# Recommendation tower: embedding gather, pairwise Gram features, normalised projection and MLP

A Trainium2 kernel in raw Bass, and a series of changes to it. Each change is traced through the code, then its result is given.

The kernel handles 512 samples as four groups of 128, and each group is 13 pairs of gathered embedding tiles, run through one software-pipelined loop of 78 steps. GpSimd gathers rows into `emb`; the tensor engine transposes, projects and combines them in the rotating PSUM buffers `TU` and `PY`, and forms per-sample Gram products in `PZ`. The Scalar engine takes squares, square roots and PSUM copies, the Vector engine applies the normalisations, and sync-queue DMAs stack the Gram entries into `zn`, `zr` and `zx`. The flat layer and the three MLP layers of each group follow in the single bank `PF`, placed by the step count `since`. Cross-engine dependencies are ordered by explicit semaphore waits; the loads, the gathers and the setup use fixed targets, and most waits in the loop use a target that grows with the group, pair or quarter.

## The inputs

The reference program's inputs, by name, type and shape:

~~~text
r_dense_t: float32 [512, 256]
ids: int32 [512, 26]
tbl_0: float32 [1250, 64]
tbl_1: float32 [12500, 64]
tbl_2: float32 [12500, 64]
tbl_3: float32 [1250, 64]
tbl_4: float32 [12500, 64]
tbl_5: float32 [1250, 64]
tbl_6: float32 [1250, 64]
tbl_7: float32 [1000, 64]
tbl_8: float32 [1250, 64]
tbl_9: float32 [1250, 64]
tbl_10: float32 [1000, 64]
tbl_11: float32 [1250, 64]
tbl_12: float32 [1250, 64]
tbl_13: float32 [1000, 64]
tbl_14: float32 [1000, 64]
tbl_15: float32 [125000, 64]
tbl_16: float32 [125000, 64]
tbl_17: float32 [1000, 64]
tbl_18: float32 [12500, 64]
tbl_19: float32 [1250, 64]
tbl_20: float32 [1250, 64]
tbl_21: float32 [1000, 64]
tbl_22: float32 [125000, 64]
tbl_23: float32 [12500, 64]
tbl_24: float32 [12500, 64]
tbl_25: float32 [1000, 64]
W_top1: float32 [768, 512]
b_top1: float32 [512]
W_top2: float32 [512, 256]
b_top2: float32 [256]
W_top3: float32 [256, 1]
L0_rec_Wd: float32 [128, 256]
L0_rec_gd: float32 [128]
L0_rec_bd: float32 [128]
L0_rec_Ws: float32 [128, 64]
L0_rec_gs: float32 [128]
L0_rec_bs: float32 [128]
L0_rec_Wsi: float32 [32, 26]
L0_rec_gsi: float32 [32]
L0_rec_bsi: float32 [32]
L0_rec_Wl: float32 [512, 528]
L0_rec_gl: float32 [512]
L0_rec_bl: float32 [512]
~~~

## The kernel

This version passes the check below.

~~~python
from contextlib import ExitStack
import numpy as np
import concourse.bass as bass
from concourse import mybir
ALU = mybir.AluOpType
ACT = mybir.ActivationFunctionType
AX_X = mybir.AxisListType.X
F32 = mybir.dt.float32
BF16 = mybir.dt.bfloat16
I32 = mybir.dt.int32
P = 128
EPS = 1e-5
B = 512
NF = 26
D = 64
E = 128
PR = 32
DENSE = 256
OUT = 512
KEPT = 384
H1 = 512
H2 = 256
GROUP = 128
NG = B // GROUP
TILES = GROUP * NF // P
PAIRS = TILES // 2
HALF = TILES // 2
QS = 16
QUARTERS = GROUP // QS
ITEMS = PR + 2
SLOTS = QS // 2
NZ = GROUP // 2
KC = PR // 8
ROW_ONE, ROW_S, ROW_XS = 32, 64, 96
ROWS_X = ROW_XS + 1
def span(tile):
    k = tile % HALF
    return P * k // NF, (P * k + P - 1) // NF
SPANS = [span(k)[1] - span(k)[0] + 1 for k in range(HALF)]
AT = [sum(SPANS[:k]) for k in range(HALF)]
NSPAN = sum(SPANS)
def pieces(tile):
    lo, hi = span(tile)
    base = (tile // HALF) * (HALF * P // NF)
    out = []
    for q in range(QUARTERS):
        a, b = max(base + lo, QS * q), min(base + hi, QS * q + QS - 1)
        if a <= b:
            out.append((q, (a - QS * q) * PR, (b - a + 1) * PR, (AT[tile % HALF] + a - base - lo) * PR))
    return out
LAST_PAIR = [((QS * NF * (q + 1) - 1) // P) // 2 for q in range(QUARTERS)]
FIRST_TILE = [QS * NF * q // P for q in range(QUARTERS)]
STEPS = NG * PAIRS
T_AHEAD, U_AHEAD = 3, 2
NORM_LAG, GRAM_LAG, COPY_LAG = 1, 2, 3
def due(step, lag):
    g, j = divmod(step - lag, PAIRS)
    return [(g, q) for q in range(QUARTERS) if LAST_PAIR[q] == j and 0 <= g < NG]
def gram_entry(p, k):
    i, c = p % PR, 4 * k + p // PR
    return None if i == c else (i, c) if i > c else (PR - 1 - i, PR - 1 - c)
STACKING = 16 * 2 * (2 * 4 + 2)
NTU, NPY = 3, 3
def wait_if_any(eng, semaphore, value):
    if value > 0:
        eng.wait_ge(semaphore, value)
def dlrm_tower(nc, t):
    ctx = ExitStack()
    with ctx:
        def sb(name, shape, dt=F32):
            return ctx.enter_context(nc.sbuf_tensor(name, shape, dt))
        def pb(name, shape):
            return ctx.enter_context(nc.psum_tensor(name, shape, F32))
        def sem(name):
            return ctx.enter_context(nc.semaphore(name))
        index_parts = sb("index_parts", [P, NG * TILES + HALF], I32)
        ids, bases = index_parts[:, 0:NG * TILES], index_parts[:, NG * TILES:]
        rows_at = sb("rows_at", [P, NG * TILES // HALF, HALF], I32)
        emb = sb("emb", [P, NG * TILES, D])
        embT = sb("embT", [P, PAIRS, P])
        proj = sb("proj", [P, PAIRS, 2, E])
        junk = sb("junk", [P, 2, E])
        u_ms = sb("u_ms", [P, PAIRS, 2])
        u_sd = sb("u_sd", [P, PAIRS, 2])
        u_r = sb("u_r", [P, PAIRS, 2])
        ysq = sb("ysq", [P, 2, QS, PR])
        y_ms = sb("y_ms", [P, QUARTERS, QS])
        y_sd = sb("y_sd", [P, QUARTERS, QS])
        y_r = sb("y_r", [P, QUARTERS, QS])
        T = sb("T", [P, GROUP, ITEMS])
        gram = sb("gram", [2 * PR, 2, ITEMS, NZ])
        zn = sb("zn", [P, KC, 2, NZ])
        zr = sb("zr", [P, KC, 2, NZ])
        zx = sb("zx", [P, 2, NZ])
        f_bn = sb("f_bn", [P, 6])
        f_mv = sb("f_mv", [P, 2])
        f_sd = sb("f_sd", [P, 1])
        f_r = sb("f_r", [P, 1])
        znorm = sb("znorm", [P, KEPT])
        zT = sb("zT", [P, KEPT // P, GROUP])
        h1 = sb("h1", [P, H1 // P, GROUP])
        h2 = sb("h2", [P, H2 // P, GROUP])
        y_row = sb("y_row", [1, B])
        wbd = sb("wbd", [P, NSPAN, PR])
        proj_w = sb("proj_w", [P, P + 2 * E])
        ident = proj_w[:, 0:P]
        wsT = proj_w[:, P:].rearrange("p (t e) -> p t e", t=2)
        comb_w = sb("comb_w", [P, HALF * PR + NSPAN + E + 2])
        wsi_rows = comb_w[:, 0:HALF * PR].rearrange("p (k c) -> p k c", c=PR)
        in_span = comb_w[:, HALF * PR:HALF * PR + NSPAN]
        gs_b = comb_w[:, HALF * PR + NSPAN:HALF * PR + NSPAN + E]
        gdbd = comb_w[:, HALF * PR + NSPAN + E:]
        wsi_m = sb("wsi_m", [P, HALF])
        ws_m = sb("ws_m", [P, 2])
        bias9 = sb("bias9", [9, E + PR])
        sel9 = sb("sel9", [9, 3, E + PR])
        part = sb("part", [9, 3, E + PR], BF16)
        rest = sb("rest", [9, 2, E + PR])
        chosen = sb("chosen", [9, 3, E + PR])
        acc9 = sb("acc9", [9, E + PR])
        bias_l = sb("bias_l", [9, E], BF16)
        bias_r = sb("bias_r", [9, QS, PR], BF16)
        wdT = sb("wdT", [P, DENSE // P, E])
        wd_m = sb("wd_m", [P, DENSE // P])
        denseT = sb("denseT", [P, DENSE // P, B])
        xsq = sb("xsq", [P, NG, E])
        x_ms = sb("x_ms", [P, NG])
        x_sd = sb("x_sd", [P, NG])
        x_r = sb("x_r", [P, NG])
        x_rows = sb("x_rows", [P, NG, E])
        xT = sb("xT", [P, B])
        xs = sb("xs", [P, NG, 2, NZ])
        wl = sb("wl", [P, KC, OUT])
        wlx = sb("wlx", [PR, OUT])
        wl5 = sb("wl5", [P, OUT])
        gb = sb("gb", [P, 4, KC])
        gg = sb("gg", [P, 4, KC])
        sel = sb("sel", [P, 2, KC, PR])
        fold = sb("fold", [P, KC, ROWS_X])
        fold_b = sb("fold_b", [P, KC, PR])
        foldx = sb("foldx", [PR, ROWS_X])
        gbsi = sb("gbsi", [PR, 2])
        mask = sb("mask", [P, KC], I32)
        glbl = sb("glbl", [P, 2, KEPT // P])
        w1 = sb("w1", [P, (KEPT + DENSE) // P, H1])
        b1 = sb("b1", [P, H1 // P])
        w2 = sb("w2", [P, H1 // P, H2])
        b2 = sb("b2", [P, H2 // P])
        w3 = sb("w3", [P, H2 // P])
        ones = sb("ones", [P, 9])
        eps = sb("eps", [P, 1])
        warm = sb("warm", [P, 1])
        TU = [pb(f"tu{i}", [P, 512]) for i in range(NTU)]
        PY = [pb(f"py{i}", [P, QS, PR]) for i in range(NPY)]
        PZ = pb("pz", [P, 512])
        PZv = PZ[:, 0:SLOTS * ITEMS].rearrange("p (b c) -> p b c", c=ITEMS)
        PF = pb("pf", [P, 512])
        l_ids = sem("l_ids")
        l_proj = sem("l_proj")
        l_comb = sem("l_comb")
        l_nine = sem("l_nine")
        l_dense = sem("l_dense")
        l_late = sem("l_late")
        rows_ready = sem("rows_ready")
        gathered = [sem(f"gathered{pair}") for pair in range(STEPS)]
        consts_ready = sem("consts_ready")
        t_done = sem("t_done")
        u_done = sem("u_done")
        y_done = sem("y_done")
        z_done = sem("z_done")
        f_done = sem("f_done")
        tz_done = sem("tz_done")
        m1_done = sem("m1_done")
        m2_done = sem("m2_done")
        m3_done = sem("m3_done")
        x_done = sem("x_done")
        sc_done = sem("sc_done")
        sc_ready = sem("sc_ready")
        xs_done = sem("xs_done")
        xt_done = sem("xt_done")
        w5_done = sem("w5_done")
        embT_ready = sem("embT_ready")
        u_ms_ready = sem("u_ms_ready")
        u_sd_ready = sem("u_sd_ready")
        ysq_ready = sem("ysq_ready")
        y_sd_ready = sem("y_sd_ready")
        xcol_ready = sem("xcol_ready")
        gram_ready = sem("gram_ready")
        f_sd_ready = sem("f_sd_ready")
        zT_ready = sem("zT_ready")
        h1_ready = sem("h1_ready")
        h2_ready = sem("h2_ready")
        y_ready = sem("y_ready")
        x_ms_ready = sem("x_ms_ready")
        xT_ready = sem("xT_ready")
        x_sd_ready = sem("x_sd_ready")
        xs_ready = sem("xs_ready")
        zx_xs_ready = sem("zx_xs_ready")
        wl5_ready = sem("wl5_ready")
        dve_setup = sem("dve_setup")
        wsT_ready = sem("wsT_ready")
        wbd_ready = sem("wbd_ready")
        wsi_ready = sem("wsi_ready")
        wd_ready = sem("wd_ready")
        bias_ready = sem("bias_ready")
        x_r_ready = sem("x_r_ready")
        x_rows_ready = sem("x_rows_ready")
        wl_ready = sem("wl_ready")
        fold_ready = sem("fold_ready")
        u_r_ready = sem("u_r_ready")
        proj_ready = sem("proj_ready")
        y_ms_ready = sem("y_ms_ready")
        y_r_ready = sem("y_r_ready")
        T_ready = sem("T_ready")
        f_bn_ready = sem("f_bn_ready")
        f_mv_ready = sem("f_mv_ready")
        f_r_ready = sem("f_r_ready")
        znorm_ready = sem("znorm_ready")
        stacked = sem("stacked")
        turned = sem("turned")
        merged = sem("merged")
        stored = sem("stored")
        block = ctx.enter_context(nc.Block())
        @block.sync
        def _(sp):
            sp.dma_start(index_parts[:, :], t["index_parts"]).then_inc(l_ids, 16)
            sp.dma_start(proj_w[:, :], t["proj_w"]).then_inc(l_proj, 16)
            sp.dma_start(bias9[:, 0:E], t["bs"].partition_broadcast(9)).then_inc(l_nine, 16)
            sp.dma_start(sel9[:, :, :], t["sel9"]).then_inc(l_nine, 16)
            sp.wait_ge(gathered[0], 32)
            for dst, src in ((wl, "wl"), (wlx, "wlx"), (gb, "gb"), (sel, "sel"), (gbsi, "gbsi"), (mask, "mask"),
                             (glbl, "glbl"), (w1, "w1"), (b1, "b1"), (w2, "w2"), (b2, "b2"), (w3, "w3")):
                sp.dma_start(dst[tuple(slice(None) for _ in dst.shape)], t[src]).then_inc(l_late, 16)
            def stack(g, samples):
                sp.wait_ge(gram_ready, g * QUARTERS + samples.stop // SLOTS)
                wait_if_any(sp, f_done, g)
                for h in range(2):
                    of = gram[PR * h:PR * h + PR, g % 2, :, samples]
                    for r in range(4):
                        sp.dma_start(zn[PR * r:PR * r + PR, :, h, samples], of[:, r:PR // 2:4, :]).then_inc(stacked, 16)
                        sp.dma_start(zr[PR * r:PR * r + PR, :, h, samples],
                                     of[:, PR - 1 - r:PR // 2 - 1:-4, :]).then_inc(stacked, 16)
                    sp.dma_start(zx[0:PR, h, samples], of[:, PR, :]).then_inc(stacked, 16)
                    sp.dma_start(zx[ROW_S:ROW_S + PR, h, samples], of[:, PR + 1, :]).then_inc(stacked, 16)
            sp.wait_ge(consts_ready, 7)
            for g in range(NG):
                stack(g, slice(0, NZ))
            sp.wait_ge(y_ready, NG)
            sp.dma_start(t["out"].rearrange("b one -> one b"), y_row[:, :]).then_inc(stored, 16)
            sp.wait_ge(stored, 16)
        @block.gpsimd
        def _(pool):
            pool.memset(eps[:, :], EPS).then_inc(consts_ready, 1)
            pool.memset(ones[:, :], 1.0).then_inc(consts_ready, 1)
            pool.wait_ge(l_ids, 16)
            def gather(tiles):
                for k in tiles:
                    pool.indirect_dma_start(
                        emb[:, k, :], None, t["tables"],
                        bass.IndirectOffsetOnAxis(ap=rows_at[:, k // HALF, k % HALF:k % HALF + 1], axis=0),
                    ).then_inc(gathered[k // 2], 16)
            pool.tensor_tensor(rows_at[:, :, :], ids.rearrange("p (h k) -> p h k", k=HALF),
                               bases.unsqueeze(1).to_broadcast([P, NG * TILES // HALF, HALF]),
                               ALU.add).then_inc(rows_ready, 1)
            pool.wait_ge(rows_ready, 1)
            gather(range(HALF))
            pool.memset(T[:, :, PR + 1:PR + 2], 1.0).then_inc(consts_ready, 1)
            pool.memset(fold[:, :, :], 0.0).then_inc(consts_ready, 1)
            pool.memset(foldx[:, :], 0.0).then_inc(consts_ready, 1)
            pool.memset(zx[:, :, :], 0.0).then_inc(consts_ready, 1)
            pool.wait_ge(consts_ready, 6)
            pool.memset(zx[ROW_ONE:ROW_ONE + 1, :, :], 1.0).then_inc(consts_ready, 1)
            pool.wait_ge(consts_ready, 7)
            gather(range(HALF, NG * TILES))
        @block.tensor
        def _(pe):
            def transposes(g, j):
                pe.wait_ge(gathered[g * PAIRS + j], 32)
                wait_if_any(pe, proj_ready, g * PAIRS + j + 1 - NTU)
                pe.transpose(TU[(PAIRS * g + j) % NTU][:, 0:P], emb[:, g * TILES + 2 * j:g * TILES + 2 * j + 2, :].rearrange("p t d -> p (t d)"),
                             ident).then_inc(t_done, 1)
            def project(g, j):
                pe.wait_ge(embT_ready, g * PAIRS + j + 1)
                pe.matmul(TU[(PAIRS * g + j) % NTU][:, P:P + 2 * E], embT[:, j, :], proj_w[:, P:],
                          start=True, stop=True).then_inc(u_done, 1)
            def combine(g, j):
                pe.wait_ge(proj_ready, g * PAIRS + j + 1)
                for tile in (2 * j, 2 * j + 1):
                    if g == 0 and tile < HALF:
                        pe.wait_ge(wbd_ready, tile + 1)
                    for q, col, n, at in pieces(tile):
                        if tile == FIRST_TILE[q]:
                            wait_if_any(pe, T_ready, g * QUARTERS + q + 1 - NPY)
                            pe.matmul(PY[(QUARTERS * g + q) % NPY][:, :, :].rearrange("p b c -> p (b c)"), bias_l[:, :],
                                      bias_r[:, :, :].rearrange("p b c -> p (b c)"),
                                      start=True, stop=False, skip_group_check=True)
                        mm = pe.matmul(PY[(QUARTERS * g + q) % NPY][:, :, :].rearrange("p b c -> p (b c)")[:, col:col + n],
                                       proj[:, j, tile % 2, :],
                                       wbd[:, :, :].rearrange("p b c -> p (b c)")[:, at:at + n],
                                       start=False, stop=col + n == QS * PR, skip_group_check=True)
                mm.then_inc(y_done, 1)
            def gram_products(g, q):
                pe.wait_ge(T_ready, g * QUARTERS + q + 1)
                if q == 0:
                    pe.wait_ge(xcol_ready, g + 1)
                wait_if_any(pe, gram_ready, g * QUARTERS + q)
                for s in range(QS):
                    h, b = s % 2, s // 2
                    of = T[:, QS * q + s, 0:ITEMS]
                    mm = pe.matmul(PZ[PR * h:PR * h + PR, ITEMS * b:ITEMS * (b + 1)], of[:, 0:PR], of,
                                   start=True, stop=True)
                mm.then_inc(z_done, 1)
            def flat_layer(g, chunks):
                for k in chunks:
                    if k == 0:
                        pe.wait_ge(merged, g + 1)
                        pe.wait_ge(zx_xs_ready, g + 1)
                        wait_if_any(pe, y_ready, g)
                        if g == 0:
                            pe.wait_ge(wl5_ready, 1)
                            pe.wait_ge(wl_ready, KC)
                    if k < KC:
                        mm = pe.matmul(PF[:, :], zn[:, k, :, :].rearrange("p h b -> p (h b)"), wl[:, k, :],
                                       start=(k == 0), stop=False)
                    else:
                        pe.matmul(PF[:, :], zx[0:ROWS_X, :, :].rearrange("p h b -> p (h b)"), wl5[0:ROWS_X, :],
                                  start=False, stop=True).then_inc(f_done, 1)
            def z_transposes(g):
                pe.wait_ge(znorm_ready, g + 1)
                for c in range(KEPT // P):
                    mm = pe.transpose(PF[:, P * c:P * c + P], znorm[:, P * c:P * c + P], ident)
                mm.then_inc(tz_done, 1)
            def mlp1(g, columns):
                pe.wait_ge(zT_ready, g + 1)
                for m in columns:
                    for n, c in enumerate((3, 4, 0, 1, 2)):
                        rhs = zT[:, c, :] if c < 3 else denseT[:, c - 3, bass.ds(g * GROUP, GROUP)]
                        mm = pe.matmul(PF[:, P * m:P * m + P], w1[:, c, P * m:P * m + P], rhs,
                                       start=(n == 0), stop=(n == 4))
                mm.then_inc(m1_done, 1)
            def mlp2(g):
                pe.wait_ge(h1_ready, g + 1)
                for m in range(H2 // P):
                    for c in range(H1 // P):
                        mm = pe.matmul(PF[:, P * m:P * m + P], w2[:, c, P * m:P * m + P], h1[:, c, :],
                                       start=(c == 0), stop=(c == H1 // P - 1))
                mm.then_inc(m2_done, 1)
            def mlp3(g):
                pe.wait_ge(h2_ready, g + 1)
                for c in range(H2 // P):
                    mm = pe.matmul(PF[0:1, 0:GROUP], w3[:, c:c + 1], h2[:, c, :],
                                   start=(c == 0), stop=(c == H2 // P - 1))
                mm.then_inc(m3_done, 1)
            def last_layers(g, since):
                if since == 8:
                    flat_layer(g, (0, 1))
                if since == 9:
                    flat_layer(g, (2, 3))
                if since == 10:
                    flat_layer(g, (4,))
                if since == 12:
                    z_transposes(g)
                if since == 14:
                    mlp1(g, (0, 1))
                if since == 15:
                    mlp1(g, (2, 3))
                if since == 17:
                    mlp2(g)
                if since == 19:
                    mlp3(g)
            def bias_sums():
                pe.wait_ge(wsi_ready, 1)
                pe.matmul(PZ[0:9, 0:PR], ones[0:NF, :], wsi_rows[0:NF, 0, :], start=True, stop=True).then_inc(sc_done, 1)
            def x_projected():
                pe.wait_ge(wd_ready, 1)
                pe.wait_ge(l_dense, 32)
                for g in range(NG):
                    for c in range(DENSE // P):
                        mm = pe.matmul(PF[:, E * g:E * g + E], denseT[:, c, GROUP * g:GROUP * (g + 1)], wdT[:, c, :],
                                       start=(c == 0), stop=(c == DENSE // P - 1))
                mm.then_inc(x_done, 1)
            def x_transposes():
                pe.wait_ge(x_rows_ready, 1)
                for g in range(NG):
                    mm = pe.transpose(PF[:, GROUP * g:GROUP * (g + 1)], x_rows[:, g, :], ident)
                mm.then_inc(xt_done, 1)
            def x_sums():
                pe.wait_ge(xT_ready, 1)
                pe.matmul(PF[0:1, :], ones[:, 0:1], xT[:, :], start=True, stop=True).then_inc(xs_done, 1)
            def folded_weights():
                pe.wait_ge(fold_ready, 1)
                pe.wait_ge(xs_ready, 1)
                for k in range(KC):
                    pe.matmul(PF[0:ROWS_X, :], fold[:, k, :], wl[:, k, :], start=(k == 0), stop=False)
                pe.matmul(PF[0:ROWS_X, :], foldx[:, :], wlx[:, :], start=False, stop=True).then_inc(w5_done, 1)
            pe.wait_ge(consts_ready, 2)
            pe.wait_ge(l_proj, 16)
            bias_sums()
            transposes(0, 0)
            pe.wait_ge(wsT_ready, 1)
            project(0, 0)
            x_projected()
            transposes(0, 1)
            project(0, 1)
            pe.wait_ge(bias_ready, 1)
            for pair in range(2, T_AHEAD):
                transposes(0, pair)
            for step in range(STEPS + 2 * PAIRS):
                g, j = divmod(step, PAIRS)
                if step < STEPS:
                    combine(g, j)
                if step + U_AHEAD < STEPS:
                    project(*divmod(step + U_AHEAD, PAIRS))
                if step + T_AHEAD < STEPS:
                    transposes(*divmod(step + T_AHEAD, PAIRS))
                if step == 0:
                    x_transposes()
                if step == 3:
                    x_sums()
                if step == 8:
                    folded_weights()
                for group, quarter in due(step, GRAM_LAG):
                    gram_products(group, quarter)
                for group in range(NG):
                    last_layers(group, step - PAIRS * (group + 1))
        @block.scalar
        def _(act):
            act.dma_start(comb_w[:, :], t["comb_w"]).then_inc(l_comb, 16)
            act.dma_start(wdT[:, :, :], t["wdT"]).then_inc(l_dense, 16)
            act.dma_start(denseT[:, :, :], t["denseT"]).then_inc(l_dense, 16)
            def embT_copy(g, j):
                act.wait_ge(t_done, g * PAIRS + j + 1)
                act.activation(embT[:, j, :], TU[(PAIRS * g + j) % NTU][:, 0:P], ACT.Copy).then_inc(embT_ready, 1)
            def u_spread(g, j):
                act.wait_ge(u_done, g * PAIRS + j + 1)
                for i in range(2):
                    a = act.activation(junk[:, i, :], TU[(PAIRS * g + j) % NTU][:, P + E * i:P + E * (i + 1)], ACT.Square,
                                       scale=float(E) ** -0.5, accum_out=u_ms[:, j, i:i + 1])
                a.then_inc(u_ms_ready, 1)
                act.wait_ge(u_ms_ready, g * PAIRS + j + 1)
                act.activation(u_sd[:, j, :], u_ms[:, j, :], ACT.Sqrt, bias=eps[:, :]).then_inc(u_sd_ready, 1)
            def y_square(g, q):
                act.wait_ge(y_done, g * PAIRS + LAST_PAIR[q] + 1)
                act.activation(ysq[:, q % 2, :, :], PY[(QUARTERS * g + q) % NPY][:, :, :], ACT.Square,
                               scale=float(PR) ** -0.5).then_inc(ysq_ready, 1)
            def y_spread(g, q):
                act.wait_ge(y_ms_ready, g * QUARTERS + q + 1)
                act.activation(y_sd[:, q, :], y_ms[:, q, :], ACT.Sqrt, bias=eps[:, :]).then_inc(y_sd_ready, 1)
            def gram_copy(g, q):
                act.wait_ge(z_done, g * QUARTERS + q + 1)
                wait_if_any(act, stacked, STACKING * (g - 1))
                act.activation(gram[:, g % 2, :, SLOTS * q:SLOTS * (q + 1)], PZv[0:2 * PR].rearrange("p b c -> p c b"),
                               ACT.Copy).then_inc(gram_ready, 1)
            def x_columns(g):
                wait_if_any(act, z_done, g * QUARTERS)
                act.activation(T[:, :, PR], xT[:, bass.ds(g * GROUP, GROUP)], ACT.Copy).then_inc(xcol_ready, 1)
            def last_layers(g, since):
                if since == 3:
                    wait_if_any(act, f_done, g)
                    act.activation(zx[ROW_XS:ROW_XS + 1, :, :].rearrange("p h b -> p (h b)"),
                                   xs[ROW_XS:ROW_XS + 1, g, :, :].rearrange("p h b -> p (h b)"),
                                   ACT.Copy).then_inc(zx_xs_ready, 1)
                if since == 11:
                    act.wait_ge(f_mv_ready, g + 1)
                    act.activation(f_sd[:, :], f_mv[:, 1:2], ACT.Sqrt, bias=eps[:, :]).then_inc(f_sd_ready, 1)
                if since == 12:
                    act.wait_ge(tz_done, g + 1)
                    for c in range(KEPT // P):
                        a = act.activation(zT[:, c, :].rearrange("p (b h) -> p h b", h=2),
                                           PF[:, P * c:P * c + P].rearrange("p (h b) -> p h b", h=2),
                                           ACT.Identity, scale=glbl[:, 0, c:c + 1], bias=glbl[:, 1, c:c + 1])
                    a.then_inc(zT_ready, 1)
                if since == 15:
                    act.wait_ge(m1_done, 2 * g + 2)
                    for m in range(H1 // P):
                        a = act.activation(h1[:, m, :], PF[:, P * m:P * m + P], ACT.Relu, bias=b1[:, m:m + 1])
                    a.then_inc(h1_ready, 1)
                if since == 18:
                    act.wait_ge(m2_done, g + 1)
                    for m in range(H2 // P):
                        a = act.activation(h2[:, m, :], PF[:, P * m:P * m + P], ACT.Relu, bias=b2[:, m:m + 1])
                    a.then_inc(h2_ready, 1)
                if since == 20:
                    act.wait_ge(m3_done, g + 1)
                    act.activation(y_row[0:1, bass.ds(g * GROUP, GROUP)], PF[0:1, 0:GROUP],
                                   ACT.Copy).then_inc(y_ready, 1)
            def x_spread():
                act.wait_ge(x_done, 1)
                for g in range(NG):
                    a = act.activation(xsq[:, g, :], PF[:, E * g:E * g + E], ACT.Square, scale=float(E) ** -0.5,
                                       accum_out=x_ms[:, g:g + 1])
                a.then_inc(x_ms_ready, 1)
                act.wait_ge(x_ms_ready, 1)
                act.activation(x_sd[:, :], x_ms[:, :], ACT.Sqrt, bias=eps[:, :]).then_inc(x_sd_ready, 1)
            def x_scaled():
                act.wait_ge(xt_done, 1)
                act.activation(xT[:, :], PF[:, :], ACT.Identity, scale=gdbd[:, 0:1],
                               bias=gdbd[:, 1:2]).then_inc(xT_ready, 1)
            act.wait_ge(consts_ready, 2)
            act.activation(warm[:, :], eps[:, :], ACT.Sqrt)
            act.wait_ge(l_comb, 16)
            embT_copy(0, 0)
            u_spread(0, 0)
            embT_copy(0, 1)
            x_spread()
            u_spread(0, 1)
            for pair in range(2, T_AHEAD):
                embT_copy(0, pair)
            for step in range(STEPS + 2 * PAIRS):
                g, j = divmod(step, PAIRS)
                if step == PAIRS:
                    act.wait_ge(l_late, 16 * 12)
                    act.wait_ge(consts_ready, 7)
                for group, quarter in due(step, COPY_LAG):
                    gram_copy(group, quarter)
                for group, quarter in due(step, 0):
                    y_square(group, quarter)
                if step + U_AHEAD < STEPS:
                    u_spread(*divmod(step + U_AHEAD, PAIRS))
                if step + T_AHEAD < STEPS:
                    embT_copy(*divmod(step + T_AHEAD, PAIRS))
                for group, quarter in due(step, 0):
                    y_spread(group, quarter)
                if step == 1:
                    x_scaled()
                if j == 2 and step < STEPS:
                    x_columns(g)
                if step == 4:
                    act.wait_ge(xs_done, 1)
                    act.activation(xs[ROW_XS:ROW_XS + 1, :, :, :].rearrange("p g h b -> p g b h"),
                                   PF[0:1, :].rearrange("p (g b h) -> p g b h", g=NG, h=2),
                                   ACT.Copy).then_inc(xs_ready, 1)
                if step == 10:
                    act.wait_ge(w5_done, 1)
                    act.activation(wl5[0:ROWS_X, :], PF[0:ROWS_X, :], ACT.Copy).then_inc(wl5_ready, 1)
                for group in range(NG):
                    last_layers(group, step - PAIRS * (group + 1))
        @block.vector
        def _(dve):
            steps = [0]
            def chain(ins):
                steps[0] += 1
                ins.then_inc(dve_setup, 1)
                dve.wait_ge(dve_setup, steps[0])
            def centre(w, m, n):
                chain(dve.tensor_reduce(m, w, AX_X, ALU.add))
                chain(dve.tensor_scalar(m, m, -1.0 / n, None, ALU.mult))
                bc = m.unsqueeze(2).to_broadcast([*w.shape]) if len(w.shape) == 3 else m.to_broadcast([*w.shape])
                return dve.tensor_tensor(w, w, bc, ALU.add)
            def bias_parts():
                dve.wait_ge(l_nine, 32)
                dve.wait_ge(sc_done, 1)
                chain(dve.tensor_copy(bias9[:, E:], PZ[0:9, 0:PR]))
                chain(dve.tensor_copy(part[:, 0, :], bias9[:, :]))
                chain(dve.tensor_tensor(rest[:, 0, :], bias9[:, :], part[:, 0, :], ALU.subtract))
                chain(dve.tensor_copy(part[:, 1, :], rest[:, 0, :]))
                chain(dve.tensor_tensor(rest[:, 1, :], rest[:, 0, :], part[:, 1, :], ALU.subtract))
                chain(dve.tensor_copy(part[:, 2, :], rest[:, 1, :]))
                chain(dve.tensor_tensor(chosen[:, :, :], part[:, :, :], sel9[:, :, :], ALU.mult))
                chain(dve.tensor_reduce(acc9[:, :], chosen[:, :, :].rearrange("p i w -> p w i"), AX_X, ALU.add))
                chain(dve.tensor_copy(bias_l[:, :], acc9[:, 0:E]))
                dve.tensor_copy(bias_r[:, :, :], acc9[:, E:].unsqueeze(1).to_broadcast([9, QS, PR])).then_inc(bias_ready, 1)
            def place(k):
                n = SPANS[k]
                dve.tensor_tensor(wbd[:, AT[k]:AT[k] + n, :], wsi_rows[:, k, :].unsqueeze(1).to_broadcast([P, n, PR]),
                                  in_span[:, AT[k]:AT[k] + n].unsqueeze(2).to_broadcast([P, n, PR]),
                                  ALU.mult).then_inc(wbd_ready, 1)
            def x_normalised():
                dve.wait_ge(x_sd_ready, 1)
                dve.reciprocal(x_r[:, :], x_sd[:, :]).then_inc(x_r_ready, 1)
                dve.wait_ge(x_r_ready, 1)
                dve.tensor_tensor(x_rows[:, :, :], PF[:, :].rearrange("p (g e) -> p g e", e=E),
                                  x_r[:, :].unsqueeze(2).to_broadcast([P, NG, E]), ALU.mult).then_inc(x_rows_ready, 1)
            def fold_weights():
                dve.wait_ge(l_late, 16 * 12)
                dve.wait_ge(consts_ready, 7)
                ga, gB, ba, bB = (gb[:, i, :] for i in range(4))
                chain(dve.tensor_tensor(gg[:, 0, :], ga, gB, ALU.mult))
                chain(dve.tensor_tensor(gg[:, 1, :], ga, bB, ALU.mult))
                chain(dve.tensor_tensor(gg[:, 2, :], gB, ba, ALU.mult))
                chain(dve.tensor_tensor(gg[:, 3, :], ba, bB, ALU.mult))
                chain(dve.tensor_tensor(fold_b[:, :, :], sel[:, 1, :, :],
                                        gg[:, 2, :].unsqueeze(2).to_broadcast([P, KC, PR]), ALU.mult))
                to = fold[:, :, ROW_S:ROW_S + PR]
                chain(dve.tensor_tensor(to, sel[:, 0, :, :], gg[:, 1, :].unsqueeze(2).to_broadcast([P, KC, PR]), ALU.mult))
                chain(dve.tensor_tensor(to, to, fold_b[:, :, :], ALU.add))
                chain(dve.tensor_scalar(fold[:, :, ROW_ONE:ROW_ONE + 1], gg[:, 3, :].unsqueeze(2), float(E), None,
                                        ALU.mult))
                chain(dve.tensor_scalar(foldx[:, 0:PR], ident[0:PR, 0:PR], gbsi[:, 0:1], None, ALU.mult))
                dve.tensor_copy(foldx[:, ROW_XS:ROW_XS + 1], gbsi[:, 1:2]).then_inc(fold_ready, 1)
            def scale_wl(k):
                dve.wait_ge(w5_done, 1)
                dve.tensor_scalar(wl[:, k, :], wl[:, k, :], gg[:, 0, k:k + 1], None, ALU.mult).then_inc(wl_ready, 1)
            def project(g, j):
                dve.wait_ge(u_sd_ready, g * PAIRS + j + 1)
                dve.reciprocal(u_r[:, j, :], u_sd[:, j, :]).then_inc(u_r_ready, 1)
                dve.wait_ge(u_r_ready, g * PAIRS + j + 1)
                for i in range(2):
                    a = dve.scalar_tensor_tensor(out=proj[:, j, i, :], in0=TU[(PAIRS * g + j) % NTU][:, P + E * i:P + E * (i + 1)],
                                                 scalar=u_r[:, j, i:i + 1], in1=gs_b,
                                                 op0=ALU.mult, op1=ALU.mult)
                a.then_inc(proj_ready, 1)
            def y_sums(g, q):
                dve.wait_ge(ysq_ready, g * QUARTERS + q + 1)
                dve.tensor_reduce(y_ms[:, q, :], ysq[:, q % 2, :, :], AX_X, ALU.add).then_inc(y_ms_ready, 1)
            def normalise(g, q):
                dve.wait_ge(y_sd_ready, g * QUARTERS + q + 1)
                dve.reciprocal(y_r[:, q, :], y_sd[:, q, :]).then_inc(y_r_ready, 1)
                dve.wait_ge(y_r_ready, g * QUARTERS + q + 1)
                dve.tensor_tensor(T[:, QS * q:QS * (q + 1), 0:PR], PY[(QUARTERS * g + q) % NPY][:, :, :],
                                  y_r[:, q, :].unsqueeze(2).to_broadcast([P, QS, PR]), ALU.mult).then_inc(T_ready, 1)
            def merge(g):
                dve.wait_ge(stacked, STACKING * (g + 1))
                flat = zr[:, :, :, :].rearrange("p k h b -> p (k h b)")
                dve.stream_shuffle(flat, flat, [PR - 1 - i for i in range(PR)]).then_inc(turned, 1)
                dve.wait_ge(turned, g + 1)
                dve.copy_predicated(zn[:, :, :, :].rearrange("p k h b -> p k (h b)"),
                                    mask[:, :].unsqueeze(2).to_broadcast([P, KC, GROUP]),
                                    zr[:, :, :, :].rearrange("p k h b -> p k (h b)")).then_inc(merged, 1)
            def last_layers(g, since):
                if since == 7:
                    merge(g)
                if since == 11:
                    dve.wait_ge(f_done, g + 1)
                    dve.bn_stats(f_bn[:, :], PF[:, :]).then_inc(f_bn_ready, 1)
                    dve.wait_ge(f_bn_ready, g + 1)
                    dve.bn_aggr(f_mv[:, :], f_bn[:, :]).then_inc(f_mv_ready, 1)
                if since == 12:
                    dve.wait_ge(f_sd_ready, g + 1)
                    dve.reciprocal(f_r[:, :], f_sd[:, :]).then_inc(f_r_ready, 1)
                    dve.wait_ge(f_r_ready, g + 1)
                    dve.tensor_scalar(znorm[:, :], PF[:, 0:KEPT], f_mv[:, 0:1], f_r[:, :],
                                      ALU.subtract, ALU.mult).then_inc(znorm_ready, 1)
            dve.wait_ge(l_proj, 16)
            centre(wsT, ws_m[:, :], E).then_inc(wsT_ready, 1)
            dve.wait_ge(l_comb, 16)
            chain(centre(wsi_rows, wsi_m[:, :], PR))
            dve.sem_inc(wsi_ready, 1)
            place(0)
            place(1)
            dve.wait_ge(l_dense, 32)
            centre(wdT[:, :, :], wd_m[:, :], E).then_inc(wd_ready, 1)
            project(0, 0)
            bias_parts()
            place(2)
            place(3)
            project(0, 1)
            x_normalised()
            for step in range(STEPS + 2 * PAIRS):
                g, j = divmod(step, PAIRS)
                for tile in (2 * step + 4, 2 * step + 5):
                    if tile < HALF:
                        place(tile)
                for group, quarter in due(step, NORM_LAG):
                    normalise(group, quarter)
                for group in range(NG):
                    if step - PAIRS * (group + 1) == 12:
                        last_layers(group, 12)
                for group, quarter in due(step, 0):
                    y_sums(group, quarter)
                if step + U_AHEAD < STEPS:
                    project(*divmod(step + U_AHEAD, PAIRS))
                if step == 6:
                    fold_weights()
                if 10 <= step < 10 + KC:
                    scale_wl(step - 10)
                for group in range(NG):
                    if step - PAIRS * (group + 1) != 12:
                        last_layers(group, step - PAIRS * (group + 1))
def layouts(inputs):
    f32 = np.float32
    a = {k: np.asarray(v) for k, v in inputs.items()}
    tables = [a[f"tbl_{f}"] for f in range(NF)]
    base = np.cumsum([0] + [x.shape[0] for x in tables[:-1]]).astype(np.int32)
    row = np.arange(HALF * P)
    out = {"tables": np.concatenate(tables, axis=0)}
    ids = a["ids"].reshape(NG * TILES, P).T
    out["index_parts"] = np.concatenate([ids, base[row % NF].reshape(HALF, P).T], axis=1)
    wsT = np.zeros((2, D, 2, E), f32)
    wsT[0, :, 0] = wsT[1, :, 1] = a["L0_rec_Ws"].T
    out["proj_w"] = np.concatenate([np.eye(P, dtype=f32), wsT.reshape(P, 2 * E)], axis=1)
    in_span = np.zeros((P, NSPAN), f32)
    for k in range(HALF):
        for p in range(P):
            in_span[p, AT[k] + (P * k + p) // NF - span(k)[0]] = 1
    wsi_rows = a["L0_rec_Wsi"].T[(row % NF).reshape(HALF, P).T]
    out["comb_w"] = np.concatenate([wsi_rows.reshape(P, HALF * PR), in_span, np.tile(a["L0_rec_gs"], (P, 1)),
                                    a["L0_rec_gd"][:, None], a["L0_rec_bd"][:, None]], axis=1)
    out["bs"] = a["L0_rec_bs"]
    nine = np.arange(9)[:, None]
    sel9 = np.zeros((9, 3, E + PR), f32)
    sel9[:, :, :E] = (nine // 3 == np.arange(3))[:, :, None]
    sel9[:, :, E:] = (nine % 3 == np.arange(3))[:, :, None]
    out["sel9"] = sel9
    out["wdT"] = np.ascontiguousarray(a["L0_rec_Wd"].T.reshape(DENSE // P, P, E).transpose(1, 0, 2))
    out["denseT"] = np.ascontiguousarray(a["r_dense_t"].T.reshape(DENSE // P, P, B).transpose(1, 0, 2))
    wl_in, gsi, bsi = a["L0_rec_Wl"], a["L0_rec_gsi"], a["L0_rec_bsi"]
    wl = np.zeros((P, KC, OUT), f32)
    gb = np.zeros((P, 4, KC), f32)
    sel = np.zeros((P, 2, KC, PR), f32)
    mask = np.zeros((P, KC), np.int32)
    for p in range(P):
        for k in range(KC):
            if gram_entry(p, k):
                i, c = gram_entry(p, k)
                wl[p, k, :] = wl_in[:, (i + 1) * i // 2 + c + 1]
                gb[p, :, k] = gsi[c], gsi[i], bsi[c], bsi[i]
                sel[p, 0, k, c] = sel[p, 1, k, i] = 1
                mask[p, k] = p % PR < 4 * k + p // PR
    out |= {"wl": wl, "gb": gb, "sel": sel, "mask": mask}
    out["wlx"] = np.stack([wl_in[:, (i + 1) * i // 2] for i in range(PR)], axis=0)
    out["gbsi"] = np.stack([gsi, bsi], axis=1)
    glbl = np.stack([a["L0_rec_gl"][:KEPT], a["L0_rec_bl"][:KEPT]])
    out["glbl"] = np.ascontiguousarray(glbl.reshape(2, KEPT // P, P).transpose(2, 0, 1))
    w1 = np.concatenate([a["W_top1"][:KEPT], a["W_top1"][OUT:]], axis=0)
    out["w1"] = np.ascontiguousarray(w1.reshape(-1, P, H1).transpose(1, 0, 2))
    out["b1"] = np.ascontiguousarray(a["b_top1"].reshape(-1, P).T)
    out["w2"] = np.ascontiguousarray(a["W_top2"].reshape(-1, P, H2).transpose(1, 0, 2))
    out["b2"] = np.ascontiguousarray(a["b_top2"].reshape(-1, P).T)
    out["w3"] = np.ascontiguousarray(a["W_top3"].reshape(-1, P).T)
    return out
def kernel(**inputs):
    import concourse.bacc as bacc
    from concourse.bass_utils import run_bass_kernel_spmd
    nc = bacc.Bacc("TRN2", target_bir_lowering=False, num_devices=1)
    arrays = {f"{k}_dram": v for k, v in layouts(inputs).items()}
    t = {k[:-5]: nc.dram_tensor(k, v.shape, mybir.dt.from_np(v.dtype), kind="ExternalInput").ap()
         for k, v in arrays.items()}
    t["out"] = nc.dram_tensor("y_dram", (B, 1), F32, kind="ExternalOutput").ap()
    dlrm_tower(nc, t)
    r = run_bass_kernel_spmd(nc, [arrays], core_ids=[0])
    return r.results[0]["y_dram"]
~~~

## The check

Each version is built for the chip and then run in the instruction-level simulator with its race detector on. The run must end, and the outputs must be finite and agree with the reference within bounds. A version can fail by a data race (a PSUM bank conflict among them), a semaphore race, a deadlock, NaN or inf, wrong values, a read of memory that it has not written, or a refusal by the build. The simulator fills memory that was never written with NaN and refuses most reads of bytes that still belong to an earlier tile.

## Change 1, to the kernel above

~~~diff
--- before.py
+++ after.py
@@ -470,9 +470,9 @@
                                            PF[:, P * c:P * c + P].rearrange("p (h b) -> p h b", h=2),
                                            ACT.Identity, scale=glbl[:, 0, c:c + 1], bias=glbl[:, 1, c:c + 1])
                     a.then_inc(zT_ready, 1)
-                if since == 15:
-                    act.wait_ge(m1_done, 2 * g + 2)
-                    for m in range(H1 // P):
+                if since in (15, 16):
+                    act.wait_ge(m1_done, 2 * g + since - 14)
+                    for m in range(2 * (since - 15), 2 * (since - 14)):
                         a = act.activation(h1[:, m, :], PF[:, P * m:P * m + P], ACT.Relu, bias=b1[:, m:m + 1])
                     a.then_inc(h1_ready, 1)
                 if since == 18:
~~~

The Relu activations that fill h1 are split into two pairs of columns, at since 15 and 16, each waiting for its own count of m1_done and each incrementing h1_ready. Two things are to be checked: whether ACT may read the first half of PF while mlp1 writes the second, and whether the count of h1_ready that mlp2 awaits covers all of h1.

`PF` is `pb("pf", [P, 512])` in fp32: 2048 bytes per partition, one PSUM bank on 128 partitions. PE runs `mlp1(g, (0, 1))` at since 14 and `mlp1(g, (2, 3))` at since 15, each ending in `mm.then_inc(m1_done, 1)`. The second call awaits only `pe.wait_ge(zT_ready, g + 1)`, which the first has already passed.

ACT at since 15 now awaits 2 * g + 1. For g = 0 the count 1 admits the Relu on `PF[:, 0:128]` while PE writes `PF[:, 256:512]`. The columns are disjoint, but the Trainium skill, page "PSUM — Partial Sum Buffer", states that two engines collide on one bank and quadrant even at disjoint columns. No wait orders this read against the second call.

`h1_ready` now rises twice per group while `mlp2` awaits g + 1, so for g = 0 the count 1 covers only `h1[:, 0:2, :]`. That second fault comes later: `mlp2` is issued at since 17, behind both `mlp1` calls, so the collision on `PF` is met first.

Verdict: it fails with a data race.

Result: the version failed with a data race.

~~~text
PsumBankConflict: PSUM bank conflict (core 0): Activation READ(pf) and the earlier PE WRITE(pf) both use PSUM bank 7, partitions 0-31, and nothing orders them: the earlier instruction is PE instruction #455 and engine Activation is only synchronized with PE instructions through #445. Two engines may not access one 2048-byte PSUM bank within the same 32-partition quadrant at the same time, reads included and whether or not their bytes overlap (here partitions 0-127 on PE and 0-127 on Activation): the bank is one single-ported RAM per partition and the hardware does not arbitrate. On trn2 the NEFF runs to completion and NRT reports TRAINIUM_NC_ERROR_TYPE_PSUM_COLLISION (NRT_EXEC_COMPLETED_WITH_ERR, code 1004), a colliding read can return corrupted data and a colliding Activation or DVE write is mostly dropped; measured for every pairing of a PE write, an Activation read or write and a DVE read or write in one block, clean across quadrants and across banks. Order the two with a semaphore wait, or put them on different banks. (neuron-cc's scheduler fences such pairs, in a pass concourse does not run; Tile serializes the accesses to each PSUM bank.)
[cut]
~~~

## Change 2, to the kernel above

~~~diff
--- before.py
+++ after.py
@@ -59,7 +59,7 @@
 def gram_entry(p, k):
     i, c = p % PR, 4 * k + p // PR
     return None if i == c else (i, c) if i > c else (PR - 1 - i, PR - 1 - c)
-STACKING = 16 * 2 * (2 * 4 + 2)
+PARTS = [(h, r) for h in range(2) for r in range(4)]
 NTU, NPY = 3, 3
 def wait_if_any(eng, semaphore, value):
     if value > 0:
@@ -231,20 +231,6 @@
             for dst, src in ((wl, "wl"), (wlx, "wlx"), (gb, "gb"), (sel, "sel"), (gbsi, "gbsi"), (mask, "mask"),
                              (glbl, "glbl"), (w1, "w1"), (b1, "b1"), (w2, "w2"), (b2, "b2"), (w3, "w3")):
                 sp.dma_start(dst[tuple(slice(None) for _ in dst.shape)], t[src]).then_inc(l_late, 16)
-            def stack(g, samples):
-                sp.wait_ge(gram_ready, g * QUARTERS + samples.stop // SLOTS)
-                wait_if_any(sp, f_done, g)
-                for h in range(2):
-                    of = gram[PR * h:PR * h + PR, g % 2, :, samples]
-                    for r in range(4):
-                        sp.dma_start(zn[PR * r:PR * r + PR, :, h, samples], of[:, r:PR // 2:4, :]).then_inc(stacked, 16)
-                        sp.dma_start(zr[PR * r:PR * r + PR, :, h, samples],
-                                     of[:, PR - 1 - r:PR // 2 - 1:-4, :]).then_inc(stacked, 16)
-                    sp.dma_start(zx[0:PR, h, samples], of[:, PR, :]).then_inc(stacked, 16)
-                    sp.dma_start(zx[ROW_S:ROW_S + PR, h, samples], of[:, PR + 1, :]).then_inc(stacked, 16)
-            sp.wait_ge(consts_ready, 7)
-            for g in range(NG):
-                stack(g, slice(0, NZ))
             sp.wait_ge(y_ready, NG)
             sp.dma_start(t["out"].rearrange("b one -> one b"), y_row[:, :]).then_inc(stored, 16)
             sp.wait_ge(stored, 16)
@@ -448,7 +434,7 @@
                 act.activation(y_sd[:, q, :], y_ms[:, q, :], ACT.Sqrt, bias=eps[:, :]).then_inc(y_sd_ready, 1)
             def gram_copy(g, q):
                 act.wait_ge(z_done, g * QUARTERS + q + 1)
-                wait_if_any(act, stacked, STACKING * (g - 1))
+                wait_if_any(act, stacked, g - 1)
                 act.activation(gram[:, g % 2, :, SLOTS * q:SLOTS * (q + 1)], PZv[0:2 * PR].rearrange("p b c -> p c b"),
                                ACT.Copy).then_inc(gram_ready, 1)
             def x_columns(g):
@@ -609,8 +595,20 @@
                 dve.wait_ge(y_r_ready, g * QUARTERS + q + 1)
                 dve.tensor_tensor(T[:, QS * q:QS * (q + 1), 0:PR], PY[(QUARTERS * g + q) % NPY][:, :, :],
                                   y_r[:, q, :].unsqueeze(2).to_broadcast([P, QS, PR]), ALU.mult).then_inc(T_ready, 1)
+            def stack(g, samples, parts, signal):
+                dve.wait_ge(gram_ready, g * QUARTERS + (samples.stop + SLOTS - 1) // SLOTS)
+                wait_if_any(dve, f_done, g)
+                for h, r in parts:
+                    of = gram[PR * h:PR * h + PR, g % 2, :, samples]
+                    dve.tensor_copy(zn[PR * r:PR * r + PR, :, h, samples], of[:, r:PR // 2:4, :])
+                    a = dve.tensor_copy(zr[PR * r:PR * r + PR, :, h, samples], of[:, PR - 1 - r:PR // 2 - 1:-4, :])
+                    if r == 3:
+                        dve.tensor_copy(zx[0:PR, h, samples], of[:, PR, :])
+                        a = dve.tensor_copy(zx[ROW_S:ROW_S + PR, h, samples], of[:, PR + 1, :])
+                if signal:
+                    a.then_inc(stacked, 1)
             def merge(g):
-                dve.wait_ge(stacked, STACKING * (g + 1))
+                dve.wait_ge(stacked, g + 1)
                 flat = zr[:, :, :, :].rearrange("p k h b -> p (k h b)")
                 dve.stream_shuffle(flat, flat, [PR - 1 - i for i in range(PR)]).then_inc(turned, 1)
                 dve.wait_ge(turned, g + 1)
@@ -618,6 +616,13 @@
                                     mask[:, :].unsqueeze(2).to_broadcast([P, KC, GROUP]),
                                     zr[:, :, :, :].rearrange("p k h b -> p k (h b)")).then_inc(merged, 1)
             def last_layers(g, since):
+                if g < NG - 1 and 3 <= since < 7:
+                    stack(g, slice(0, NZ), PARTS[2 * (since - 3):2 * (since - 2)], since == 6)
+                if g == NG - 1:
+                    if since in (0, 1):
+                        stack(g, slice(0, NZ - 2 * SLOTS), PARTS[4 * since:4 * since + 4], False)
+                    if since == 3:
+                        stack(g, slice(NZ - 2 * SLOTS, NZ), PARTS, True)
                 if since == 7:
                     merge(g)
                 if since == 11:
~~~

The stacking of gram into zn, zr and zx moves from DMAs on the sync queue to tensor_copy instructions on the Vector engine, with stacked raised once per group. Two things are to be checked: whether each gram_ready count awaited in stack covers the samples read and can be reached there, and whether the single increment of stacked stands for every copy that merge and gram_copy rely on.

Quarter q of a group fills eight places of the last axis of `gram`, the axis that `samples` indexes, and raises `gram_ready` once. For g < 3, `stack` reads samples 0 to 63 and awaits 8g + 8. Quarter 7 has `LAST_PAIR` 12, so its `normalise`, `gram_products` and `gram_copy` fall at since 0, 1 and 2, ahead of `stack` at since 3. For g = 3, samples 0 to 47 await 24 + 6 = 30; quarter 5 has `LAST_PAIR` 9, so its copy falls one step before since 0. Samples 48 to 63 await 32 at since 3. Each count covers its samples and comes from earlier steps.

One call per group signals: since 6 for g < 3, since 3 for g = 3. Its last part is (1, 3), so the increment sits on the final copy into `zx`. VectorE's queue is strict FIFO, so every earlier copy precedes it. `merge` awaits g + 1. `gram_copy` awaits g - 1, which shows that group g - 2 has been read out of the same `g % 2` half. `wait_if_any(dve, f_done, g)` protects `zn` and `zx` until PE has read the preceding group. The removed `sp.wait_ge(consts_ready, 7)`, which put the stacking behind GpSimd's memsets of `zx`, is replaced by the same wait in `fold_weights`, which DVE passes at step 6, before the first `stack` at step 16.

Verdict: it passes the check.

Result: the version passed the check.

## Change 3, on top of change 2

~~~diff
--- before.py
+++ after.py
@@ -51,7 +51,7 @@
 LAST_PAIR = [((QS * NF * (q + 1) - 1) // P) // 2 for q in range(QUARTERS)]
 FIRST_TILE = [QS * NF * q // P for q in range(QUARTERS)]
 STEPS = NG * PAIRS
-T_AHEAD, U_AHEAD = 3, 2
+T_AHEAD, U_AHEAD = 4, 2
 NORM_LAG, GRAM_LAG, COPY_LAG = 1, 2, 3
 def due(step, lag):
     g, j = divmod(step - lag, PAIRS)
@@ -244,7 +244,7 @@
                     pool.indirect_dma_start(
                         emb[:, k, :], None, t["tables"],
                         bass.IndirectOffsetOnAxis(ap=rows_at[:, k // HALF, k % HALF:k % HALF + 1], axis=0),
-                    ).then_inc(gathered[k // 2], 16)
+                    ).then_inc(gathered[k // 2 % PAIRS], 16)
             pool.tensor_tensor(rows_at[:, :, :], ids.rearrange("p (h k) -> p h k", k=HALF),
                                bases.unsqueeze(1).to_broadcast([P, NG * TILES // HALF, HALF]),
                                ALU.add).then_inc(rows_ready, 1)
~~~

Transposes run four pairs ahead instead of three, and the gathers signal gathered[k // 2 % PAIRS] instead of one semaphore per pair. Two things are to be checked: whether proj_ready shows that the TU buffer is free when a transpose four pairs ahead writes it, and whether every element of gathered on which transposes waits receives its 32 from the gathers of that pair.

At step s PE transposes pair n = s + 4 into `TU[n % 3]` and awaits `proj_ready` at n - 2, which means DVE has projected pair n - 3, the buffer's earlier occupant. DVE's `project` awaits `u_sd_ready`, which follows ACT's reads of that buffer. Pair n - 3 = s + 1 is projected at step s - 1, so the wait is met and this place holds.

Tile k now signals `gathered[k // 2 % PAIRS]` with PAIRS = 13. Tiles 0 and 1 bring `gathered[0]` to 32, and tile 26 takes it to 48. The loop in `gather` holds only the DMA, so tile 26 goes out whether or not `sp.wait_ge(gathered[0], 32)` has passed. Each gather's 16 arrives as one per DMA engine, so 32 can include part of tile 26's. PE's `transposes(0, 0)` reads `emb` on the same count.

A second fault is that `transposes(1, 0)` awaits `gathered[13]`, while signalled indices run from 0 to 12. It parks PE at step 9, but a deadlock shows only when all engines stop, after tile 26 is issued. The race is met first.

Verdict: it fails with a semaphore race.

Result: the version failed with a semaphore race.

~~~text
SemaphoreRace: Pool (I-166) increments semaphore 107:gathered0 from 32 to 48 and is not ordered after SP (I-57)'s wait for it >= 32, which can be met by Pool (I-81) (incremented it to 16), Pool (I-84) (incremented it to 32) and also by Pool (I-84) (incremented it to 32) and this update: on hardware the wait may pass after either.
~~~

## Change 4, on top of change 2

~~~diff
--- before.py
+++ after.py
@@ -51,7 +51,7 @@
 LAST_PAIR = [((QS * NF * (q + 1) - 1) // P) // 2 for q in range(QUARTERS)]
 FIRST_TILE = [QS * NF * q // P for q in range(QUARTERS)]
 STEPS = NG * PAIRS
-T_AHEAD, U_AHEAD = 3, 2
+T_AHEAD, U_AHEAD = 4, 2
 NORM_LAG, GRAM_LAG, COPY_LAG = 1, 2, 3
 def due(step, lag):
     g, j = divmod(step - lag, PAIRS)
@@ -325,7 +325,7 @@
                                        start=(n == 0), stop=(n == 4))
                 mm.then_inc(m1_done, 1)
             def mlp2(g):
-                pe.wait_ge(h1_ready, g + 1)
+                pe.wait_ge(h1_ready, 2 * g + 2)
                 for m in range(H2 // P):
                     for c in range(H1 // P):
                         mm = pe.matmul(PF[:, P * m:P * m + P], w2[:, c, P * m:P * m + P], h1[:, c, :],
@@ -456,9 +456,9 @@
                                            PF[:, P * c:P * c + P].rearrange("p (h b) -> p h b", h=2),
                                            ACT.Identity, scale=glbl[:, 0, c:c + 1], bias=glbl[:, 1, c:c + 1])
                     a.then_inc(zT_ready, 1)
-                if since == 15:
-                    act.wait_ge(m1_done, 2 * g + 2)
-                    for m in range(H1 // P):
+                if since in (15, 16):
+                    act.wait_ge(m1_done, 2 * g + since - 14)
+                    for m in range(2 * (since - 15), 2 * (since - 14)):
                         a = act.activation(h1[:, m, :], PF[:, P * m:P * m + P], ACT.Relu, bias=b1[:, m:m + 1])
                     a.then_inc(h1_ready, 1)
                 if since == 18:
~~~

Transposes run four pairs ahead instead of three, and h1 is produced in two halves, with mlp2 waiting for h1_ready at 2 * g + 2. Two things are to be checked: whether proj_ready frees each TU buffer before the earlier transpose writes it without a circular wait, and whether m1_done and h1_ready order mlp1, the two halves and mlp2 on PF and h1.

At step s PE transposes pair s + 4 and awaits `proj_ready` at s + 2. That count means pair s + 1, the earlier occupant of the same one of three `TU` buffers, has been projected by DVE. PE's `project` for pair s + 1, ACT's `u_spread` and DVE's `project` all fall at step s - 1, so the buffer is free and no circle forms.

`h1_ready` rises twice per group, and `mlp2` awaits 2 * g + 2, which covers both halves of `h1`. `m1_done` also rises twice: `mlp1(g, (0, 1))` at since 14 and `mlp1(g, (2, 3))` at since 15, the second awaiting only `zT_ready`, already met.

ACT's first half awaits 2 * g + 1, so for g = 0 it may read `PF[:, 0:128]` once columns 0 and 1 of `mlp1` are finished. PE is then free to be writing `PF[:, 256:512]`. `PF` holds 512 fp32 per partition, exactly one 2 KiB bank, and two engines may not access one bank and quadrant together even at disjoint columns. That read is ordered against the first call only, so the two engines race on the bank.

Verdict: it fails with a data race.

Result: the version failed with a data race.

~~~text
PsumBankConflict: PSUM bank conflict (core 0): Activation READ(pf) and the earlier PE WRITE(pf) both use PSUM bank 7, partitions 0-31, and nothing orders them: the earlier instruction is PE instruction #456 and engine Activation is only synchronized with PE instructions through #446. Two engines may not access one 2048-byte PSUM bank within the same 32-partition quadrant at the same time, reads included and whether or not their bytes overlap (here partitions 0-127 on PE and 0-127 on Activation): the bank is one single-ported RAM per partition and the hardware does not arbitrate. On trn2 the NEFF runs to completion and NRT reports TRAINIUM_NC_ERROR_TYPE_PSUM_COLLISION (NRT_EXEC_COMPLETED_WITH_ERR, code 1004), a colliding read can return corrupted data and a colliding Activation or DVE write is mostly dropped; measured for every pairing of a PE write, an Activation read or write and a DVE read or write in one block, clean across quadrants and across banks. Order the two with a semaphore wait, or put them on different banks. (neuron-cc's scheduler fences such pairs, in a pass concourse does not run; Tile serializes the accesses to each PSUM bank.)
[cut]
~~~
